# A change to a kernel

A Trainium2 kernel in Tile for eight cores. Each change is traced through the code before it is run; then its result is given, and at the end why.

## The inputs

From the reference program:

~~~python
kernel_name = 'mk_adj_preln_d2_adj_r2_b9e55c'
~~~

The reference program's inputs, by name, type and shape, before any split over the cores:

~~~text
x: bfloat16 [5120, 64]
adj: bfloat16 [5120, 5120]
L0_gnn_W_u: bfloat16 [64, 64]
L0_gnn_diag_u: bfloat16 [2048]
L0_gnn_par_u: bfloat16 [2]
L0_gnn_W_i: bfloat16 [64, 64]
L0_gnn_diag_i: bfloat16 [3072]
L0_gnn_par_i: bfloat16 [2]
L0_gnn_ln_gamma: bfloat16 [64]
L0_gnn_ln_beta: bfloat16 [64]
L1_gnn_W: bfloat16 [64, 128]
~~~

## The kernel

This version passes the check below.

~~~python
import concourse.bass as bass
from concourse import mybir
from concourse.masks import make_identity
BF = mybir.dt.bfloat16
F32 = mybir.dt.float32
ALU = mybir.AluOpType
ACTF = mybir.ActivationFunctionType
AX = mybir.AxisListType
GROUPS = [list(range(8))]
P = 128
NT = 40
EPS = 1e-5
def input_shard_spec():
    mesh = ("core_a", "core_b", "hbm")
    return {"adj": (None, mesh), "x": (mesh, None)}
def kernel(tc, ins, outs):
    nc = tc.nc
    adj, x, out = ins["adj"], ins["x"], outs[0]
    PE = mybir.EngineType.PE
    with (
        tc.sbuf_pool(name="sb", bufs=1) as sb,
        tc.sbuf_pool(name="wk", bufs=3) as wk,
        tc.psum_pool(name="ps", bufs=1) as ps,
    ):
        def bank(i, shape, dt, name):
            return ps.tile(shape, dt, offset=i * 2048, name=name)
        xo = sb.tile([P, 5, 64], BF, name="xo")
        nc.sync.dma_start(out=xo[:], in_=x.rearrange("(k p) f -> p k f", p=P))
        nat = sb.tile([P, NT, 640], BF, name="nat")
        src = adj.rearrange("(j p) n -> p j n", p=P)
        edges = [0, 1, 2, 4, 8, 12, 16, 20, 24, 28, 32, 36, 38, 40]
        for a, b in zip(edges, edges[1:]):
            nc.sync.dma_start(out=nat[:, a:b], in_=src[:, a:b])
        dg = sb.tile([NT, P], BF, name="dg")
        nc.scalar.dma_start(out=dg[0:16], in_=ins["L0_gnn_diag_u"].rearrange("(j p) -> j p", p=P))
        nc.scalar.dma_start(out=dg[16:40], in_=ins["L0_gnn_diag_i"].rearrange("(j p) -> j p", p=P))
        wui = sb.tile([P, 64], BF, name="wui")
        nc.scalar.dma_start(out=wui[0:64], in_=ins["L0_gnn_W_u"][:, :])
        nc.scalar.dma_start(out=wui[64:128], in_=ins["L0_gnn_W_i"][:, :])
        par = sb.tile([P, 2], BF, name="par")
        nc.scalar.dma_start(out=par[0:64], in_=ins["L0_gnn_par_u"][:].partition_broadcast(64))
        nc.scalar.dma_start(out=par[64:128], in_=ins["L0_gnn_par_i"][:].partition_broadcast(64))
        w1 = sb.tile([64, P], BF, name="w1")
        nc.scalar.dma_start(out=w1[:], in_=ins["L1_gnn_W"][:, :])
        gam = sb.tile([P, 64], BF, name="gam")
        nc.scalar.dma_start(out=gam[:], in_=ins["L0_gnn_ln_gamma"][:].partition_broadcast(P))
        bet = sb.tile([P, 64], BF, name="bet")
        nc.scalar.dma_start(out=bet[:], in_=ins["L0_gnn_ln_beta"][:].partition_broadcast(P))
        idb = sb.tile([P, P], BF, name="idb")
        make_identity(nc, idb[:])
        epst = sb.tile([P, 1], F32, name="epst")
        nc.vector.memset(epst[:], EPS)
        adjT = sb.tile([P, NT, 5, P], BF, name="adjT")
        eall = sb.tile([P, 8, 5, 64], BF, name="eall")
        rcv1 = [sb.tile([P, 8, 65], BF, name=f"rcv1_{b}") for b in range(5)]
        rcv2 = [sb.tile([P, 8, 64], BF, name=f"rcv2_{b}") for b in range(5)]
        fin = [sb.tile([P, 8, 64], BF, name=f"fin_{b}") for b in range(5)]
        pid = nc.vector.partition_id()
        with tc.manual_schedule(engines={PE}):
            setup = bank(1, [P, 1024], BF, "setup")
            nc.tensor.transpose(setup[:, 0:NT], dg[:], idb[0:NT, 0:NT])
            nc.tensor.transpose(setup[0:64, 64:128], w1[:, 0:64], idb[0:64, 0:64])
            nc.tensor.transpose(setup[0:64, 128:192], w1[:, 64:128], idb[0:64, 0:64])
            mu = sb.tile([P, 2, NT], F32, name="mu")
            nc.vector.memset(mu[:], 0.0)
            nc.vector.tensor_copy(mu[:, 0, 0:16], setup[:, 0:16])
            nc.vector.tensor_copy(mu[:, 1, 16:40], setup[:, 16:40])
            muo = sb.tile([P, 2, 5], F32, name="muo")
            nc.vector.tensor_copy(muo[:], mu[:, :, bass.ds(pid * 5, 5)])
            w1t = sb.tile([P, P], BF, name="w1t")
            nc.vector.memset(w1t[:], 0.0)
            nc.vector.tensor_copy(w1t[0:64, :], setup[0:64, 64:192])
            pp = sb.tile([P, 1], F32, name="pp")
            nc.vector.tensor_mul(pp[:], par[:, 0:1], par[:, 1:2])
            wf = sb.tile([P, 64], F32, name="wf")
            wsum = sb.tile([P, 1], F32, name="wsum")
            nc.vector.tensor_scalar(wf[:], wui[:], pp[:], None, ALU.mult)
            nc.vector.reduce_sum(wsum[:], wf[:], AX.X)
            nc.vector.tensor_scalar(wsum[:], wsum[:], 1.0 / 64, None, ALU.mult)
            wc = sb.tile([P, 64], BF, name="wc")
            nc.vector.tensor_scalar(wc[:], wf[:], wsum[:], None, ALU.subtract)
            def bc(ap):
                return ap.unsqueeze(2).to_broadcast([P, 5, 64])
            s0 = sb.tile([P, 5], F32, name="s0")
            nc.vector.reduce_sum(s0[:], xo[:], AX.X)
            nc.vector.tensor_scalar(s0[:], s0[:], 1.0 / 64, None, ALU.mult)
            xm = sb.tile([P, 5, 64], F32, name="xm")
            nc.vector.tensor_sub(xm[:], xo[:], bc(s0[:]))
            sq = sb.tile([P, 5, 64], F32, name="sq")
            nc.scalar.activation(sq[:], xm[:], ACTF.Square)
            v0 = sb.tile([P, 5], F32, name="v0")
            nc.vector.reduce_sum(v0[:], sq[:], AX.X)
            nc.scalar.activation(v0[:], v0[:], ACTF.Sqrt, bias=epst[:], scale=1.0 / 64)
            r0 = sb.tile([P, 5], F32, name="r0")
            nc.vector.reciprocal(r0[:], v0[:])
            ego = sb.tile([P, 5, 64], F32, name="ego")
            nc.vector.scalar_tensor_tensor(ego[:], xm[:], 0.0, bc(r0[:]), ALU.max, ALU.mult)
            hd = sb.tile([P, 5, 2, 64], BF, name="hd")
            for t in range(2):
                nc.vector.tensor_mul(hd[:, :, t, :], ego[:], bc(muo[:, t, :]))
            em0 = sb.tile([P, 5], F32, name="em0")
            nc.vector.reduce_sum(em0[:], ego[:], AX.X)
            nc.vector.tensor_scalar(em0[:], em0[:], 1.0 / 64, None, ALU.mult)
            egoc = sb.tile([P, 5, 64], F32, name="egoc")
            nc.vector.tensor_sub(egoc[:], ego[:], bc(em0[:]))
            base = sb.tile([P, 5, 64], F32, name="base")
            nc.gpsimd.tensor_add(base[:], ego[:], xo[:])
            nc.gpsimd.tensor_add(base[:], base[:], bet[:].unsqueeze(1).to_broadcast([P, 5, 64]))
            ta = bank(6, [P, 5, 64], F32, "ta")
            def trans(j):
                pt = bank(2 + j % 4, [P, 5, P], BF, f"pt{j}")
                for k in range(5):
                    nc.tensor.transpose(pt[:, k, :], nat[:, j, k * P:(k + 1) * P], idb[:])
                if j % 5 in (1, 3):
                    nc.scalar.copy(adjT[:, j], pt[:])
                else:
                    nc.vector.tensor_copy(adjT[:, j], pt[:])
            def stage_a(j):
                for k in range(5):
                    nc.tensor.matmul(
                        ta[:, k, :], lhsT=nat[:, j, k * P:(k + 1) * P], rhs=eall[:, j // 5, j % 5, :],
                        start=(j == 0 and k == 0), stop=(j == NT - 1), skip_group_check=True)
            for j in range(8):
                trans(j)
            eT = bank(7, [P, 5, P], BF, "eT")
            for k in range(5):
                nc.tensor.transpose(eT[:, k, :], hd[:, k].rearrange("p t f -> p (t f)"), idb[:])
            eTs = sb.tile([P, 5, P], BF, name="eTs")
            nc.vector.tensor_copy(eTs[:], eT[:])
            em = bank(0, [P, 5, 64], F32, "em")
            for k in range(5):
                nc.tensor.matmul(em[:, k, :], lhsT=eTs[:, k, :], rhs=wc[:], start=(k == 0), stop=True,
                                 skip_group_check=True)
            eo = sb.tile([P, 5, 64], BF, name="eo")
            nc.vector.tensor_add(eo[:], em[:], egoc[:])
            with tc.collective(replica_groups=GROUPS, shared_outs=[eall[:]], sems=1) as cc:
                inc = cc.remote_dma_broadcast_einops(
                    eall[:], eo[:], remote_sem=cc.sems[0], repeat="R p k f -> S p R k f")
                cc.wait_inc(cc.sems[0], inc, acquire=[eall[:]])
            na = 0
            for j in range(8, NT):
                trans(j)
                if j >= 16:
                    for _ in range(2):
                        if na < j:
                            stage_a(na)
                            na += 1
            while na < NT:
                stage_a(na)
                na += 1
            tb = sb.tile([P, 5, 65], BF, name="tb")
            nc.vector.memset(tb[:, :, 64:65], 1.0)
            nc.vector.tensor_copy(tb[:, :, 0:64], ta[:])
            x2 = sb.tile([P, 5, 64], F32, name="x2")
            y0 = sb.tile([P, 5, 64], F32, name="y0")
            rdeg = sb.tile([P, 5], F32, name="rdeg")
            u = sb.tile([P, 5, P], BF, name="u")
            nc.gpsimd.memset(u[:], 0.0)
            g = sb.tile([P, 5, 64], BF, name="g")
            y = sb.tile([P, 5, 64], BF, name="y")
            def stage_b(b):
                hs = sb.tile([P, 8, 65], BF, name=f"hs{b}")
                for half in range(2):
                    hp = bank(4 + 2 * (b % 2) + half, [P, 4, 65], F32, f"hp{b}_{half}")
                    for q in range(4):
                        j = 5 * (4 * half + q) + b
                        for k in range(5):
                            nc.tensor.matmul(hp[:, q, :], lhsT=adjT[:, j, k, :], rhs=tb[:, k, :],
                                             start=(q == 0 and k == 0), stop=(k == 4), skip_group_check=True)
                    if half:
                        nc.scalar.copy(hs[:, 4:8, :], hp[:])
                    else:
                        nc.vector.tensor_copy(hs[:, 0:4, :], hp[:])
                return hs
            def chunk_reduce(b):
                cb = bank(b % 3, [P, 512], F32, f"cb{b}")
                for s in range(8):
                    nc.tensor.matmul(cb[:, 0:65], lhsT=idb[:], rhs=rcv1[b][:, s, :], start=(s == 0), stop=(s == 7))
                return cb
            def chunk_ln(b, cb):
                st = wk.tile([P, 8], F32, name="st")
                junk = wk.tile([P, 64], F32, name="junk")
                nc.scalar.activation(junk[:], cb[:, 0:64], ACTF.Square, accum_out=st[:, 0:1])
                nc.scalar.activation(st[:, 1:2], st[:, 0:1], ACTF.Sqrt, bias=epst[:], scale=1.0 / 64)
                nc.vector.reciprocal(st[:, 2:3], st[:, 1:2])
                z = wk.tile([P, 64], F32, name="z")
                nc.vector.scalar_tensor_tensor(z[:], cb[:, 0:64], st[:, 2:3], gam[:], ALU.mult, ALU.mult)
                nc.vector.scalar_tensor_tensor(x2[:, b], z[:], 1.0, base[:, b], ALU.mult, ALU.add,
                                               accum_out=st[:, 3:4])
                nc.vector.tensor_scalar(st[:, 4:5], st[:, 3:4], -1.0 / 64, None, ALU.mult)
                nc.vector.tensor_scalar(u[:, b, 0:64], x2[:, b], st[:, 4:5], 0.0, ALU.add, ALU.max)
                junk2 = wk.tile([P, 64], F32, name="junk2")
                nc.scalar.activation(junk2[:], x2[:, b], ACTF.Square, bias=st[:, 4:5], accum_out=st[:, 5:6])
                nc.scalar.activation(st[:, 6:7], st[:, 5:6], ACTF.Sqrt, bias=epst[:], scale=1.0 / 64)
                nc.vector.reciprocal(st[:, 7:8], st[:, 6:7])
                nc.vector.tensor_scalar(rdeg[:, b:b + 1], cb[:, 64:65], 1.0, None, ALU.add)
                nc.vector.reciprocal(rdeg[:, b:b + 1], rdeg[:, b:b + 1])
                return st
            def chunk_t(b, cb):
                uT = cb[:, 256:320].bitcast(BF)
                nc.tensor.transpose(uT, u[:, b], idb[:])
                us = wk.tile([P, P], BF, name="us")
                nc.vector.tensor_copy(us[:], uT)
                return us
            def chunk_g(b, cb, us, st):
                nc.tensor.matmul(cb[:, 128:256], lhsT=us[:], rhs=w1t[:], start=True, stop=True)
                nc.scalar.activation(g[:, b], cb[:, 192:256], ACTF.Copy, scale=st[:, 7:8])
                nc.vector.scalar_tensor_tensor(y0[:, b], cb[:, 128:192], st[:, 7:8], x2[:, b], ALU.mult, ALU.add)
            acc = {}
            def stage_c(b, ks):
                if b not in acc:
                    acc[b] = bank(3 + b, [P, 8, 64], F32, f"acc{b}")
                for s in range(8):
                    j = 5 * s + b
                    for k in ks:
                        nc.tensor.matmul(acc[b][:, s, :], lhsT=adjT[:, j, k, :], rhs=g[:, k, :],
                                         start=(s == 0 and k == 0), stop=(k == 4), skip_group_check=True)
            with tc.collective(replica_groups=GROUPS, shared_outs=[r[:] for r in rcv1], sems=5) as cc:
                for b in range(5):
                    hs = stage_b(b)
                    inc = cc.remote_dma_broadcast_einops(
                        rcv1[b][:], hs[:], remote_sem=cc.sems[b], rearrange="R p S f -> S p R f")
                    cc.wait_inc(cc.sems[b], inc, acquire=[rcv1[b][:]])
            cbs, sts = {}, {}
            def chunk_all(b):
                cb = chunk_reduce(b)
                st = chunk_ln(b, cb)
                us = chunk_t(b, cb)
                chunk_g(b, cb, us, st)
            for b in range(4):
                chunk_all(b)
            for k in range(2):
                for b in range(5):
                    stage_c(b, [k])
            chunk_all(4)
            with tc.collective(replica_groups=GROUPS, shared_outs=[r[:] for r in rcv2], sems=5) as cc:
                for b in range(5):
                    stage_c(b, [2, 3, 4])
                    ns = sb.tile([P, 8, 64], BF, name=f"ns{b}")
                    nc.vector.tensor_copy(ns[:, 0:4], acc[b][:, 0:4])
                    nc.scalar.copy(ns[:, 4:8], acc[b][:, 4:8])
                    inc = cc.remote_dma_broadcast_einops(
                        rcv2[b][:], ns[:], remote_sem=cc.sems[b], rearrange="R p S f -> S p R f")
                    cc.wait_inc(cc.sems[b], inc, acquire=[rcv2[b][:]])
            with tc.collective(replica_groups=GROUPS, shared_outs=[r[:] for r in fin], sems=5) as cc:
                for b in range(5):
                    nr = bank(b % 3, [P, 64], F32, f"nr{b}")
                    for s in range(8):
                        nc.tensor.matmul(nr[:], lhsT=idb[:], rhs=rcv2[b][:, s, :], start=(s == 0), stop=(s == 7))
                    nc.vector.scalar_tensor_tensor(y[:, b], nr[:], rdeg[:, b:b + 1], y0[:, b], ALU.mult, ALU.add)
                    inc = cc.remote_dma_broadcast_einops(
                        fin[b][:], y[:, b], remote_sem=cc.sems[b], repeat="R p f -> S p R f")
                    cc.wait_inc(cc.sems[b], inc, acquire=[fin[b][:]])
            ov = out.rearrange("(r k p) f -> k p r f", k=5, p=P)
            for b in range(5):
                nc.sync.dma_start(out=ov[b], in_=fin[b][:])
~~~

## The check

Each version is built for the chip and then run in the instruction-level simulator with its race detector on. The run must end, and the outputs must be finite and agree with the reference within bounds. A version can fail by a data race, a semaphore race, a deadlock, NaN or inf, wrong values, a read of memory that it has not written, or a refusal by the build. The simulator fills memory that was never written with NaN and refuses most reads of bytes that still belong to an earlier tile. Tile gives a tile its slot at its first write; tiles of one tag take their slots in the order in which the code first writes them, while other ready work may be reordered; a deadlock over slots is found when the kernel is built.

## Change 1, to the kernel above

~~~diff
--- before.py
+++ after.py
@@ -10,13 +10,56 @@
 P = 128
 NT = 40
 EPS = 1e-5
+LAT = {("PE", "PE"): 0.0, ("DVE", "DVE"): 0.13, ("ACT", "ACT"): 0.05}
+class Plan:
+    def __init__(self):
+        self.ops = []
+    def op(self, engs, deps, fn, prio=0.0, ready=0.0, banks=None, frees=None):
+        o = dict(engs=engs, deps=[d for d in deps if d is not None], fn=fn, prio=prio, ready=ready,
+                 banks=banks, frees=frees, i=len(self.ops))
+        self.ops.append(o)
+        return o
+    def run(self, banks):
+        free = {"PE": 0.0, "DVE": 0.0, "ACT": 0.0}
+        pool = {b: 0.0 for b in banks}
+        left = list(self.ops)
+        while left:
+            best = None
+            for o in left:
+                if any("end" not in d for d in o["deps"]):
+                    continue
+                if o["banks"] and not pool:
+                    continue
+                for eng, dur in o["engs"]:
+                    t = max([o["ready"]] + [d["end"] + LAT.get((d["eng"], eng), 0.18 if eng != "NET" else 0.0)
+                                            for d in o["deps"]])
+                    if o["banks"]:
+                        t = max(t, min(pool.values()))
+                    t = max(t, free.get(eng, 0.0))
+                    flex = dur if len(o["engs"]) > 1 else 0.0
+                    key = (t + flex * 0.5, o["prio"], o["i"])
+                    if best is None or key < best[0]:
+                        best = (key, o, eng, t, dur)
+            _, o, eng, t, dur = best
+            o["eng"], o["start"], o["end"] = eng, t, t + dur
+            if eng in free:
+                free[eng] = t + dur
+            if o["banks"]:
+                b = min(pool, key=pool.get)
+                del pool[b]
+                o["bank"] = b
+            if o["frees"]:
+                pool[o["frees"]["bank"]] = t + dur + 0.18
+            left.remove(o)
+        for o in sorted(self.ops, key=lambda o: o["start"]):
+            o["fn"](o)
 def input_shard_spec():
     mesh = ("core_a", "core_b", "hbm")
     return {"adj": (None, mesh), "x": (mesh, None)}
 def kernel(tc, ins, outs):
     nc = tc.nc
     adj, x, out = ins["adj"], ins["x"], outs[0]
-    PE = mybir.EngineType.PE
+    ET = mybir.EngineType
     with (
         tc.sbuf_pool(name="sb", bufs=1) as sb,
         tc.sbuf_pool(name="wk", bufs=3) as wk,
@@ -24,233 +67,323 @@
     ):
         def bank(i, shape, dt, name):
             return ps.tile(shape, dt, offset=i * 2048, name=name)
+        pl = Plan()
+        V, S, T_ = nc.vector, nc.scalar, nc.tensor
+        dep = mybir.DependencyInfo(mybir.DependencyClass.Sync, mybir.DependencyReason.DATA)
         xo = sb.tile([P, 5, 64], BF, name="xo")
-        nc.sync.dma_start(out=xo[:], in_=x.rearrange("(k p) f -> p k f", p=P))
-        nat = sb.tile([P, NT, 640], BF, name="nat")
-        src = adj.rearrange("(j p) n -> p j n", p=P)
-        edges = [0, 1, 2, 4, 8, 12, 16, 20, 24, 28, 32, 36, 38, 40]
-        for a, b in zip(edges, edges[1:]):
-            nc.sync.dma_start(out=nat[:, a:b], in_=src[:, a:b])
-        dg = sb.tile([NT, P], BF, name="dg")
-        nc.scalar.dma_start(out=dg[0:16], in_=ins["L0_gnn_diag_u"].rearrange("(j p) -> j p", p=P))
-        nc.scalar.dma_start(out=dg[16:40], in_=ins["L0_gnn_diag_i"].rearrange("(j p) -> j p", p=P))
+        nc.sync.dma_start(out=xo[:], in_=x.rearrange("(p k) f -> p k f", p=P))
+        nat = sb.tile([P, 8, 5, 640], BF, name="nat")
+        src = adj.rearrange("(s p k) n -> p s k n", s=8, p=P)
+        def load(j):
+            return nc.sync.dma_start(out=nat[:, j // 5, j % 5], in_=src[:, j // 5, j % 5])
+        NE = 14
+        for j in range(NE):
+            load(j)
+        par = sb.tile([P, 2], BF, name="par")
         wui = sb.tile([P, 64], BF, name="wui")
-        nc.scalar.dma_start(out=wui[0:64], in_=ins["L0_gnn_W_u"][:, :])
-        nc.scalar.dma_start(out=wui[64:128], in_=ins["L0_gnn_W_i"][:, :])
-        par = sb.tile([P, 2], BF, name="par")
-        nc.scalar.dma_start(out=par[0:64], in_=ins["L0_gnn_par_u"][:].partition_broadcast(64))
-        nc.scalar.dma_start(out=par[64:128], in_=ins["L0_gnn_par_i"][:].partition_broadcast(64))
-        w1 = sb.tile([64, P], BF, name="w1")
-        nc.scalar.dma_start(out=w1[:], in_=ins["L1_gnn_W"][:, :])
-        gam = sb.tile([P, 64], BF, name="gam")
-        nc.scalar.dma_start(out=gam[:], in_=ins["L0_gnn_ln_gamma"][:].partition_broadcast(P))
-        bet = sb.tile([P, 64], BF, name="bet")
-        nc.scalar.dma_start(out=bet[:], in_=ins["L0_gnn_ln_beta"][:].partition_broadcast(P))
+        S.dma_start(out=par[0:64], in_=ins["L0_gnn_par_u"][:].partition_broadcast(64))
+        S.dma_start(out=par[64:128], in_=ins["L0_gnn_par_i"][:].partition_broadcast(64))
+        S.dma_start(out=wui[0:64], in_=ins["L0_gnn_W_u"][:, :])
+        S.dma_start(out=wui[64:128], in_=ins["L0_gnn_W_i"][:, :])
+        S.preload_act_table(ACTF.Sqrt)
+        dg = sb.tile([8, 640], BF, name="dg")
+        du, di = ins["L0_gnn_diag_u"], ins["L0_gnn_diag_i"]
+        nc.gpsimd.dma_start(out=dg[0:3, :], in_=du[0:1920].rearrange("(j p) -> j p", j=3))
+        nc.gpsimd.dma_start(out=dg[3:4, 0:128], in_=du[1920:2048].rearrange("(j p) -> j p", j=1))
+        nc.gpsimd.dma_start(out=dg[3:4, 128:640], in_=di[0:512].rearrange("(j p) -> j p", j=1))
+        nc.gpsimd.dma_start(out=dg[4:8, :], in_=di[512:3072].rearrange("(j p) -> j p", j=4))
         idb = sb.tile([P, P], BF, name="idb")
         make_identity(nc, idb[:])
+        mask = sb.tile([P, 2, 5, 8], F32, name="mask")
+        nc.gpsimd.memset(mask[:], 1.0)
+        nc.gpsimd.affine_select(out=mask[:, 0], in_=mask[:, 0], compare_op=ALU.is_gt, fill=0.0, base=2048,
+                                pattern=[[-1, 5], [-640, 8]], channel_multiplier=-5)
+        nc.gpsimd.affine_select(out=mask[:, 1], in_=mask[:, 1], compare_op=ALU.is_ge, fill=0.0, base=-2048,
+                                pattern=[[1, 5], [640, 8]], channel_multiplier=5)
+        w1 = sb.tile([64, P], BF, name="w1")
+        nc.gpsimd.dma_start(out=w1[:], in_=ins["L1_gnn_W"][:, :])
+        gam = sb.tile([P, 64], BF, name="gam")
+        nc.gpsimd.dma_start(out=gam[:], in_=ins["L0_gnn_ln_gamma"][:].partition_broadcast(P))
+        bet = sb.tile([P, 64], BF, name="bet")
+        nc.gpsimd.dma_start(out=bet[:], in_=ins["L0_gnn_ln_beta"][:].partition_broadcast(P))
+        w1t = sb.tile([P, P], BF, name="w1t")
+        nc.gpsimd.memset(w1t[:], 0.0)
+        tb = sb.tile([P, 5, 65], BF, name="tb")
+        nc.gpsimd.memset(tb[:, :, 64:65], 1.0)
+        u = sb.tile([P, 5, P], BF, name="u")
+        nc.gpsimd.memset(u[:], 0.0)
         epst = sb.tile([P, 1], F32, name="epst")
-        nc.vector.memset(epst[:], EPS)
+        V.memset(epst[:], EPS)
         adjT = sb.tile([P, NT, 5, P], BF, name="adjT")
         eall = sb.tile([P, 8, 5, 64], BF, name="eall")
         rcv1 = [sb.tile([P, 8, 65], BF, name=f"rcv1_{b}") for b in range(5)]
         rcv2 = [sb.tile([P, 8, 64], BF, name=f"rcv2_{b}") for b in range(5)]
         fin = [sb.tile([P, 8, 64], BF, name=f"fin_{b}") for b in range(5)]
-        pid = nc.vector.partition_id()
-        with tc.manual_schedule(engines={PE}):
-            setup = bank(1, [P, 1024], BF, "setup")
-            nc.tensor.transpose(setup[:, 0:NT], dg[:], idb[0:NT, 0:NT])
-            nc.tensor.transpose(setup[0:64, 64:128], w1[:, 0:64], idb[0:64, 0:64])
-            nc.tensor.transpose(setup[0:64, 128:192], w1[:, 64:128], idb[0:64, 0:64])
-            mu = sb.tile([P, 2, NT], F32, name="mu")
-            nc.vector.memset(mu[:], 0.0)
-            nc.vector.tensor_copy(mu[:, 0, 0:16], setup[:, 0:16])
-            nc.vector.tensor_copy(mu[:, 1, 16:40], setup[:, 16:40])
-            muo = sb.tile([P, 2, 5], F32, name="muo")
-            nc.vector.tensor_copy(muo[:], mu[:, :, bass.ds(pid * 5, 5)])
-            w1t = sb.tile([P, P], BF, name="w1t")
-            nc.vector.memset(w1t[:], 0.0)
-            nc.vector.tensor_copy(w1t[0:64, :], setup[0:64, 64:192])
-            pp = sb.tile([P, 1], F32, name="pp")
-            nc.vector.tensor_mul(pp[:], par[:, 0:1], par[:, 1:2])
-            wf = sb.tile([P, 64], F32, name="wf")
-            wsum = sb.tile([P, 1], F32, name="wsum")
-            nc.vector.tensor_scalar(wf[:], wui[:], pp[:], None, ALU.mult)
-            nc.vector.reduce_sum(wsum[:], wf[:], AX.X)
-            nc.vector.tensor_scalar(wsum[:], wsum[:], 1.0 / 64, None, ALU.mult)
-            wc = sb.tile([P, 64], BF, name="wc")
-            nc.vector.tensor_scalar(wc[:], wf[:], wsum[:], None, ALU.subtract)
+        pid = V.partition_id()
+        bufs = [eall, *rcv1, *rcv2, *fin]
+        with (
+            tc.manual_schedule(engines={ET.PE, ET.DVE, ET.Activation}),
+            tc.collective(replica_groups=GROUPS, shared_outs=[t[:] for t in bufs], sems=16) as cc,
+        ):
+            def send(dst, srct, sem, **kw):
+                inc = cc.remote_dma_broadcast_einops(dst, srct, remote_sem=cc.sems[sem], **kw)
+                cc.wait_inc(cc.sems[sem], inc, acquire=[dst])
+            def dve(dur, deps, fn, **kw):
+                return pl.op([("DVE", dur)], deps, lambda o: fn(), **kw)
+            def act(dur, deps, fn, **kw):
+                return pl.op([("ACT", dur)], deps, lambda o: fn(), **kw)
+            def pe(dur, deps, fn, **kw):
+                return pl.op([("PE", dur)], deps, lambda o: fn(), **kw)
+            def net(dur, deps, fn, **kw):
+                return pl.op([("NET", dur)], deps, lambda o: fn(), **kw)
             def bc(ap):
                 return ap.unsqueeze(2).to_broadcast([P, 5, 64])
-            s0 = sb.tile([P, 5], F32, name="s0")
-            nc.vector.reduce_sum(s0[:], xo[:], AX.X)
-            nc.vector.tensor_scalar(s0[:], s0[:], 1.0 / 64, None, ALU.mult)
+            pp = sb.tile([P, 1], F32, name="pp")
+            wf = sb.tile([P, 64], F32, name="wf")
+            wsum = sb.tile([P, 2], F32, name="wsum")
+            wc = sb.tile([P, 64], BF, name="wc")
+            w_1 = act(0.2, [], lambda: S.activation(pp[:], par[:, 0:1], ACTF.Copy, scale=par[:, 1:2]), ready=3.6)
+            w_2 = act(0.3, [w_1], lambda: S.activation(wf[:], wui[:], ACTF.Copy, scale=pp[:],
+                                                       accum_out=wsum[:, 0:1]), ready=4.2)
+            w_3 = act(0.2, [w_2], lambda: S.mul(wsum[:, 1:2], wsum[:, 0:1], -1.0 / 64))
+            w_4 = act(0.2, [w_3], lambda: S.activation(wc[:], wf[:], ACTF.Identity, bias=wsum[:, 1:2]))
+            setup = bank(0, [P, 1024], BF, "setup")
+            mu = sb.tile([P, 2, 5, 8], F32, name="mu")
+            muo = sb.tile([P, 2, 5], F32, name="muo")
+            dgT = setup[:, 0:40].rearrange("p (k r) -> p k r", k=5)
+            def f_dg():
+                for k in range(5):
+                    T_.transpose(dgT[:, k, :], dg[:].rearrange("r (p k) -> r k p", k=5)[:, k, :], idb[0:8, 0:8])
+            d_1 = pe(0.3, [], f_dg, ready=4.0)
+            d_2 = dve(0.15, [d_1], lambda: V.tensor_mul(
+                mu[:], mask[:], dgT.unsqueeze(1).to_broadcast([P, 2, 5, 8])))
+            d_3 = dve(0.1, [d_2], lambda: V.tensor_copy(muo[:], mu[:, :, :, bass.ds(pid, 1)].rearrange(
+                "p t k o -> p t (k o)")))
+            bs = sb.tile([P, 5, 6], F32, name="bs")
+            mv = sb.tile([P, 5, 2], F32, name="mv")
+            sd = sb.tile([P, 5], F32, name="sd")
+            r0 = sb.tile([P, 5], F32, name="r0")
             xm = sb.tile([P, 5, 64], F32, name="xm")
-            nc.vector.tensor_sub(xm[:], xo[:], bc(s0[:]))
-            sq = sb.tile([P, 5, 64], F32, name="sq")
-            nc.scalar.activation(sq[:], xm[:], ACTF.Square)
-            v0 = sb.tile([P, 5], F32, name="v0")
-            nc.vector.reduce_sum(v0[:], sq[:], AX.X)
-            nc.scalar.activation(v0[:], v0[:], ACTF.Sqrt, bias=epst[:], scale=1.0 / 64)
-            r0 = sb.tile([P, 5], F32, name="r0")
-            nc.vector.reciprocal(r0[:], v0[:])
+            rm = sb.tile([P, 2, 5], F32, name="rm")
+            hd = sb.tile([P, 2, 5, 64], BF, name="hd")
             ego = sb.tile([P, 5, 64], F32, name="ego")
-            nc.vector.scalar_tensor_tensor(ego[:], xm[:], 0.0, bc(r0[:]), ALU.max, ALU.mult)
-            hd = sb.tile([P, 5, 2, 64], BF, name="hd")
-            for t in range(2):
-                nc.vector.tensor_mul(hd[:, :, t, :], ego[:], bc(muo[:, t, :]))
             em0 = sb.tile([P, 5], F32, name="em0")
-            nc.vector.reduce_sum(em0[:], ego[:], AX.X)
-            nc.vector.tensor_scalar(em0[:], em0[:], 1.0 / 64, None, ALU.mult)
             egoc = sb.tile([P, 5, 64], F32, name="egoc")
-            nc.vector.tensor_sub(egoc[:], ego[:], bc(em0[:]))
+            def f_bs():
+                for k in range(5):
+                    V.bn_stats(bs[:, k, :], xo[:, k, :])
+            def f_ba():
+                for k in range(5):
+                    V.bn_aggr(mv[:, k, :], bs[:, k, :])
+            def f_hd():
+                V.scalar_tensor_tensor(
+                    hd[:], xm[:].unsqueeze(1).to_broadcast([P, 2, 5, 64]), 0.0,
+                    rm[:].unsqueeze(3).to_broadcast([P, 2, 5, 64]), ALU.max, ALU.mult)
+            l_1 = dve(0.65, [], f_bs, ready=2.3, prio=-9)
+            l_2 = dve(0.4, [l_1], f_ba, prio=-9)
+            l_3 = act(0.2, [l_2], lambda: S.activation(sd[:], mv[:, :, 1], ACTF.Sqrt, bias=epst[:]), prio=-9)
+            l_4 = dve(0.4, [l_2], lambda: V.tensor_sub(xm[:], xo[:], bc(mv[:, :, 0])), prio=-9)
+            l_5 = dve(0.1, [l_3], lambda: V.reciprocal(r0[:], sd[:]), prio=-9)
+            l_6 = dve(0.1, [l_5, d_3], lambda: V.tensor_mul(
+                rm[:], muo[:], r0[:].unsqueeze(1).to_broadcast([P, 2, 5])), prio=-9)
+            l_7 = dve(0.75, [l_6, l_4], f_hd, prio=-9)
+            l_8 = dve(0.4, [l_5, l_4], lambda: V.scalar_tensor_tensor(
+                ego[:], xm[:], 0.0, bc(r0[:]), ALU.max, ALU.mult), prio=-5)
+            l_9 = dve(0.4, [l_8], lambda: V.reduce_sum(em0[:], ego[:], AX.X), prio=-5)
+            l_10 = dve(0.4, [l_9], lambda: V.scalar_tensor_tensor(
+                egoc[:], bc(em0[:]), -1.0 / 64, ego[:], ALU.mult, ALU.add), prio=-5)
+            eT = bank(7, [P, 5, P], BF, "eT")
+            eTs = sb.tile([P, 5, P], BF, name="eTs")
+            eo = sb.tile([P, 5, 64], BF, name="eo")
+            em = bank(0, [P, 5, 64], F32, "em")
+            def f_eT():
+                for k in range(5):
+                    T_.transpose(eT[:, k, :], hd[:, :, k, :], idb[:])
+            def f_em():
+                for k in range(5):
+                    T_.matmul(em[:, k, :], lhsT=eTs[:, k, :], rhs=wc[:], start=(k == 0), stop=True,
+                              skip_group_check=True)
+            st_eo = {}
+            def f_eo():
+                st_eo["i"] = V.tensor_add(eo[:], em[:], egoc[:])
+            def f_eg():
+                send(eall[:], eo[:], 15, repeat="R p k f -> S p R k f")
+                for j in range(NE, NT):
+                    ld = load(j)
+                    if j == NE:
+                        tc.add_manual_dep(ld.ins, st_eo["i"].ins.name, dep,
+                                          reason="the gather takes the DMA engines first")
+            e_1 = pe(0.3, [l_7], f_eT, prio=-9)
+            e_2 = [dve(0.25, [e_1], lambda: V.tensor_copy(eTs[:, 0:3], eT[:, 0:3]), prio=-9),
+                   act(0.27, [e_1], lambda: S.copy(eTs[:, 3:5], eT[:, 3:5]), prio=-9)]
+            e_3 = pe(0.2, [*e_2, w_4, d_2], f_em, prio=-9)
+            e_4 = dve(0.4, [e_3, l_10], f_eo, prio=-9)
+            e_5 = net(2.75, [e_4], f_eg)
+            ta = bank(6, [P, 5, 64], F32, "ta")
+            def arrive(j):
+                return 2.75 + 0.497 * j + (1.9 if j >= NE else 0.0)
+            ptile = {}
+            def f_t(o, j):
+                pt = ptile[j] = bank(o["bank"], [P, 5, P], BF, f"pt{j}")
+                for k in range(5):
+                    T_.transpose(pt[:, k, :], nat[:, j // 5, j % 5, k * P:(k + 1) * P], idb[:])
+            def f_tc(o, j):
+                if o["eng"] == "DVE":
+                    V.tensor_copy(adjT[:, j], ptile[j][:])
+                else:
+                    S.copy(adjT[:, j], ptile[j][:])
+            na = [0]
+            def f_a(j):
+                for k in range(5):
+                    T_.matmul(ta[:, k, :], lhsT=nat[:, j // 5, j % 5, k * P:(k + 1) * P], rhs=eall[:, j // 5, j % 5, :],
+                              start=(na[0] == 0 and k == 0), stop=(na[0] == NT - 1), skip_group_check=True)
+                na[0] += 1
+            evac, a_ops = {}, []
+            for j in range(NT):
+                t_op = pl.op([("PE", 0.31)], [], lambda o, j=j: f_t(o, j), ready=arrive(j), banks=True,
+                             prio=50 + (10 if j % 5 == 4 else 0))
+                evac[j] = pl.op([("DVE", 0.4), ("ACT", 0.58)], [t_op], lambda o, j=j: f_tc(o, j), prio=10, frees=t_op)
+                a_ops.append(pe(0.16, [e_5], lambda j=j: f_a(j), ready=arrive(j), prio=20))
             base = sb.tile([P, 5, 64], F32, name="base")
-            nc.gpsimd.tensor_add(base[:], ego[:], xo[:])
-            nc.gpsimd.tensor_add(base[:], base[:], bet[:].unsqueeze(1).to_broadcast([P, 5, 64]))
-            ta = bank(6, [P, 5, 64], F32, "ta")
-            def trans(j):
-                pt = bank(2 + j % 4, [P, 5, P], BF, f"pt{j}")
-                for k in range(5):
-                    nc.tensor.transpose(pt[:, k, :], nat[:, j, k * P:(k + 1) * P], idb[:])
-                if j % 5 in (1, 3):
-                    nc.scalar.copy(adjT[:, j], pt[:])
-                else:
-                    nc.vector.tensor_copy(adjT[:, j], pt[:])
-            def stage_a(j):
-                for k in range(5):
-                    nc.tensor.matmul(
-                        ta[:, k, :], lhsT=nat[:, j, k * P:(k + 1) * P], rhs=eall[:, j // 5, j % 5, :],
-                        start=(j == 0 and k == 0), stop=(j == NT - 1), skip_group_check=True)
-            for j in range(8):
-                trans(j)
-            eT = bank(7, [P, 5, P], BF, "eT")
-            for k in range(5):
-                nc.tensor.transpose(eT[:, k, :], hd[:, k].rearrange("p t f -> p (t f)"), idb[:])
-            eTs = sb.tile([P, 5, P], BF, name="eTs")
-            nc.vector.tensor_copy(eTs[:], eT[:])
-            em = bank(0, [P, 5, 64], F32, "em")
-            for k in range(5):
-                nc.tensor.matmul(em[:, k, :], lhsT=eTs[:, k, :], rhs=wc[:], start=(k == 0), stop=True,
-                                 skip_group_check=True)
-            eo = sb.tile([P, 5, 64], BF, name="eo")
-            nc.vector.tensor_add(eo[:], em[:], egoc[:])
-            with tc.collective(replica_groups=GROUPS, shared_outs=[eall[:]], sems=1) as cc:
-                inc = cc.remote_dma_broadcast_einops(
-                    eall[:], eo[:], remote_sem=cc.sems[0], repeat="R p k f -> S p R k f")
-                cc.wait_inc(cc.sems[0], inc, acquire=[eall[:]])
-            na = 0
-            for j in range(8, NT):
-                trans(j)
-                if j >= 16:
-                    for _ in range(2):
-                        if na < j:
-                            stage_a(na)
-                            na += 1
-            while na < NT:
-                stage_a(na)
-                na += 1
-            tb = sb.tile([P, 5, 65], BF, name="tb")
-            nc.vector.memset(tb[:, :, 64:65], 1.0)
-            nc.vector.tensor_copy(tb[:, :, 0:64], ta[:])
+            def f_base():
+                nc.gpsimd.tensor_add(base[:], ego[:], xo[:])
+                nc.gpsimd.tensor_add(base[:], base[:], bet[:].unsqueeze(1).to_broadcast([P, 5, 64]))
+            def f_w1():
+                T_.transpose(eT[0:64, 0, 0:64], w1[:, 0:64], idb[0:64, 0:64])
+                T_.transpose(eT[0:64, 0, 64:128], w1[:, 64:128], idb[0:64, 0:64])
+            net(0.0, [l_8, e_5], f_base)
+            q_1 = pe(0.1, [e_5], f_w1, prio=15)
+            q_2 = act(0.2, [q_1], lambda: S.copy(w1t[0:64, :], eT[0:64, 0, :]), prio=12)
+            t_1 = [dve(0.26, a_ops, lambda: V.tensor_copy(tb[:, 0:3, 0:64], ta[:, 0:3]), prio=-5),
+                   act(0.16, a_ops, lambda: S.copy(tb[:, 3:5, 0:64], ta[:, 3:5]), prio=-5)]
             x2 = sb.tile([P, 5, 64], F32, name="x2")
             y0 = sb.tile([P, 5, 64], F32, name="y0")
             rdeg = sb.tile([P, 5], F32, name="rdeg")
-            u = sb.tile([P, 5, P], BF, name="u")
-            nc.gpsimd.memset(u[:], 0.0)
             g = sb.tile([P, 5, 64], BF, name="g")
             y = sb.tile([P, 5, 64], BF, name="y")
-            def stage_b(b):
-                hs = sb.tile([P, 8, 65], BF, name=f"hs{b}")
-                for half in range(2):
-                    hp = bank(4 + 2 * (b % 2) + half, [P, 4, 65], F32, f"hp{b}_{half}")
-                    for q in range(4):
-                        j = 5 * (4 * half + q) + b
-                        for k in range(5):
-                            nc.tensor.matmul(hp[:, q, :], lhsT=adjT[:, j, k, :], rhs=tb[:, k, :],
-                                             start=(q == 0 and k == 0), stop=(k == 4), skip_group_check=True)
-                    if half:
-                        nc.scalar.copy(hs[:, 4:8, :], hp[:])
-                    else:
-                        nc.vector.tensor_copy(hs[:, 0:4, :], hp[:])
-                return hs
-            def chunk_reduce(b):
-                cb = bank(b % 3, [P, 512], F32, f"cb{b}")
+            hps, hss = {}, {}
+            def f_b(b, s):
+                half, q = divmod(s, 4)
+                if q == 0:
+                    hps[b, half] = bank((7, 6, 4, 5)[(2 * b + half) % 4], [P, 4, 65], F32, f"hp{b}_{half}")
+                for k in range(5):
+                    T_.matmul(hps[b, half][:, q, :], lhsT=adjT[:, 5 * s + b, k, :], rhs=tb[:, k, :],
+                              start=(q == 0 and k == 0), stop=(k == 4), skip_group_check=True)
+            def f_hs(b, half):
+                if half == 0:
+                    hss[b] = sb.tile([P, 8, 65], BF, name=f"hs{b}")
+                    V.tensor_copy(hss[b][:, 0:4, :], hps[b, 0][:])
+                else:
+                    S.copy(hss[b][:, 4:8, :], hps[b, 1][:])
+            def f_bsend(b):
+                send(rcv1[b][:], hss[b][:], b, rearrange="R p S f -> S p R f")
+            bn, b_units, b_evac = {}, [], {}
+            for b in range(5):
+                units = []
                 for s in range(8):
-                    nc.tensor.matmul(cb[:, 0:65], lhsT=idb[:], rhs=rcv1[b][:, s, :], start=(s == 0), stop=(s == 7))
-                return cb
-            def chunk_ln(b, cb):
-                st = wk.tile([P, 8], F32, name="st")
+                    d = [*t_1, evac[5 * s + b]]
+                    if b >= 2:
+                        d.append(b_evac[b - 2, s // 4])
+                    units.append(pe(0.165, d, lambda b=b, s=s: f_b(b, s), prio=100 + b))
+                b_evac[b, 0] = dve(0.34, units[0:4], lambda b=b: f_hs(b, 0), prio=-4)
+                b_evac[b, 1] = act(0.27, units[4:8], lambda b=b: f_hs(b, 1), prio=-4)
+                bn[b] = net(1.7, [b_evac[b, 0], b_evac[b, 1]], lambda b=b: f_bsend(b))
+                b_units += units
+            cbs, sts, uss, zs = {}, {}, {}, {}
+            def f_r(b):
+                cb = cbs[b] = bank(b % 3, [P, 512], F32, f"cb{b}")
+                sts[b] = sb.tile([P, 24], F32, name=f"st{b}")
+                zs[b] = sb.tile([P, 64], F32, name=f"z{b}")
+                uss[b] = sb.tile([P, P], BF, name=f"us{b}")
+                for s in range(8):
+                    T_.matmul(cb[:, 0:65], lhsT=idb[:], rhs=rcv1[b][:, s, :], start=(s == 0), stop=(s == 7))
+            def f_sq(b):
                 junk = wk.tile([P, 64], F32, name="junk")
-                nc.scalar.activation(junk[:], cb[:, 0:64], ACTF.Square, accum_out=st[:, 0:1])
-                nc.scalar.activation(st[:, 1:2], st[:, 0:1], ACTF.Sqrt, bias=epst[:], scale=1.0 / 64)
-                nc.vector.reciprocal(st[:, 2:3], st[:, 1:2])
-                z = wk.tile([P, 64], F32, name="z")
-                nc.vector.scalar_tensor_tensor(z[:], cb[:, 0:64], st[:, 2:3], gam[:], ALU.mult, ALU.mult)
-                nc.vector.scalar_tensor_tensor(x2[:, b], z[:], 1.0, base[:, b], ALU.mult, ALU.add,
-                                               accum_out=st[:, 3:4])
-                nc.vector.tensor_scalar(st[:, 4:5], st[:, 3:4], -1.0 / 64, None, ALU.mult)
-                nc.vector.tensor_scalar(u[:, b, 0:64], x2[:, b], st[:, 4:5], 0.0, ALU.add, ALU.max)
-                junk2 = wk.tile([P, 64], F32, name="junk2")
-                nc.scalar.activation(junk2[:], x2[:, b], ACTF.Square, bias=st[:, 4:5], accum_out=st[:, 5:6])
-                nc.scalar.activation(st[:, 6:7], st[:, 5:6], ACTF.Sqrt, bias=epst[:], scale=1.0 / 64)
-                nc.vector.reciprocal(st[:, 7:8], st[:, 6:7])
-                nc.vector.tensor_scalar(rdeg[:, b:b + 1], cb[:, 64:65], 1.0, None, ALU.add)
-                nc.vector.reciprocal(rdeg[:, b:b + 1], rdeg[:, b:b + 1])
-                return st
-            def chunk_t(b, cb):
-                uT = cb[:, 256:320].bitcast(BF)
-                nc.tensor.transpose(uT, u[:, b], idb[:])
-                us = wk.tile([P, P], BF, name="us")
-                nc.vector.tensor_copy(us[:], uT)
-                return us
-            def chunk_g(b, cb, us, st):
-                nc.tensor.matmul(cb[:, 128:256], lhsT=us[:], rhs=w1t[:], start=True, stop=True)
-                nc.scalar.activation(g[:, b], cb[:, 192:256], ACTF.Copy, scale=st[:, 7:8])
-                nc.vector.scalar_tensor_tensor(y0[:, b], cb[:, 128:192], st[:, 7:8], x2[:, b], ALU.mult, ALU.add)
-            acc = {}
-            def stage_c(b, ks):
+                S.activation(junk[:], cbs[b][:, 0:64], ACTF.Square, accum_out=sts[b][:, 0:1])
+            def f_sd(b):
+                S.activation(sts[b][:, 1:2], sts[b][:, 0:1], ACTF.Sqrt, bias=epst[:], scale=1.0 / 64)
+            def f_z(b):
+                V.scalar_tensor_tensor(zs[b][:], cbs[b][:, 0:64], sts[b][:, 2:3], gam[:], ALU.mult, ALU.mult)
+            def f_x2(b):
+                V.tensor_add(x2[:, b], zs[b][:], base[:, b])
+            def f_sd2(b):
+                S.activation(sts[b][:, 12:13], sts[b][:, 11:12], ACTF.Sqrt, bias=epst[:])
+            def f_u(b):
+                V.tensor_scalar(u[:, b, 0:64], x2[:, b], sts[b][:, 10:11], 0.0, ALU.subtract, ALU.max)
+            def f_uT(b):
+                T_.transpose(cbs[b][:, 256:320].bitcast(BF), u[:, b], idb[:])
+            def f_us(b):
+                V.tensor_copy(uss[b][:], cbs[b][:, 256:320].bitcast(BF))
+            def f_g(b):
+                T_.matmul(cbs[b][:, 128:256], lhsT=uss[b][:], rhs=w1t[:], start=True, stop=True)
+            def f_gs(b):
+                V.tensor_scalar(g[:, b], cbs[b][:, 192:256], sts[b][:, 13:14], None, ALU.mult)
+            def f_y0(b):
+                V.scalar_tensor_tensor(y0[:, b], cbs[b][:, 128:192], sts[b][:, 13:14], x2[:, b], ALU.mult, ALU.add)
+            def f_rd(b):
+                V.tensor_scalar(sts[b][:, 14:15], cbs[b][:, 64:65], 1.0, None, ALU.add)
+                V.reciprocal(rdeg[:, b:b + 1], sts[b][:, 14:15])
+            gs, done = {}, {}
+            for b in range(5):
+                r = pe(0.27, [bn[b], *done.get(b - 3, [])], lambda b=b: f_r(b), prio=10 + b)
+                a1 = act(0.2, [r], lambda b=b: f_sq(b), prio=b)
+                a2 = act(0.2, [a1], lambda b=b: f_sd(b), prio=b)
+                a3 = dve(0.07, [a2], lambda b=b: V.reciprocal(sts[b][:, 2:3], sts[b][:, 1:2]), prio=b)
+                a4 = dve(0.2, [a3], lambda b=b: f_z(b), prio=b)
+                a5 = dve(0.14, [a4], lambda b=b: f_x2(b), prio=b)
+                a6 = dve(0.13, [a5], lambda b=b: V.bn_stats(sts[b][:, 4:10], x2[:, b]), prio=b)
+                a7 = dve(0.07, [a6], lambda b=b: V.bn_aggr(sts[b][:, 10:12], sts[b][:, 4:10]), prio=b)
+                a8 = act(0.2, [a7], lambda b=b: f_sd2(b), prio=b)
+                a9 = dve(0.16, [a7], lambda b=b: f_u(b), prio=b)
+                a10 = pe(0.07, [a9], lambda b=b: f_uT(b), prio=b)
+                a11 = dve(0.13, [a10], lambda b=b: f_us(b), prio=b)
+                a12 = dve(0.07, [a8], lambda b=b: V.reciprocal(sts[b][:, 13:14], sts[b][:, 12:13]), prio=b)
+                a13 = pe(0.07, [a11, q_2], lambda b=b: f_g(b), prio=b)
+                gs[b] = dve(0.13, [a13, a12], lambda b=b: f_gs(b), prio=b)
+                a15 = dve(0.2, [a13, a12], lambda b=b: f_y0(b), prio=30 + b)
+                a16 = dve(0.27, [r], lambda b=b: f_rd(b), prio=40 + b)
+                done[b] = [gs[b], a15, a16]
+            acc, nss = {}, {}
+            def f_c(b, k, s):
                 if b not in acc:
                     acc[b] = bank(3 + b, [P, 8, 64], F32, f"acc{b}")
+                T_.matmul(acc[b][:, s, :], lhsT=adjT[:, 5 * s + b, k, :], rhs=g[:, k, :],
+                          start=(s == 0 and k == 0), stop=(k == 4), skip_group_check=True)
+            def f_ns(b, half):
+                if half == 0:
+                    V.tensor_copy(nss[b][:, 0:4], acc[b][:, 0:4])
+                else:
+                    S.copy(nss[b][:, 4:8], acc[b][:, 4:8])
+            def f_csend(b):
+                send(rcv2[b][:], nss[b][:], 5 + b, rearrange="R p S f -> S p R f")
+            order = [(b, k) for k in range(3) for b in range(5)] + [(0, 3), (1, 3), (2, 3), (0, 4), (1, 4), (2, 4)]
+            order += [(3, 3), (3, 4), (4, 3), (4, 4)]
+            c_units = {b: [] for b in range(5)}
+            for n, (b, k) in enumerate(order):
+                prev = c_units[b][-8:]
                 for s in range(8):
-                    j = 5 * s + b
-                    for k in ks:
-                        nc.tensor.matmul(acc[b][:, s, :], lhsT=adjT[:, j, k, :], rhs=g[:, k, :],
-                                         start=(s == 0 and k == 0), stop=(k == 4), skip_group_check=True)
-            with tc.collective(replica_groups=GROUPS, shared_outs=[r[:] for r in rcv1], sems=5) as cc:
-                for b in range(5):
-                    hs = stage_b(b)
-                    inc = cc.remote_dma_broadcast_einops(
-                        rcv1[b][:], hs[:], remote_sem=cc.sems[b], rearrange="R p S f -> S p R f")
-                    cc.wait_inc(cc.sems[b], inc, acquire=[rcv1[b][:]])
-            cbs, sts = {}, {}
-            def chunk_all(b):
-                cb = chunk_reduce(b)
-                st = chunk_ln(b, cb)
-                us = chunk_t(b, cb)
-                chunk_g(b, cb, us, st)
-            for b in range(4):
-                chunk_all(b)
-            for k in range(2):
-                for b in range(5):
-                    stage_c(b, [k])
-            chunk_all(4)
-            with tc.collective(replica_groups=GROUPS, shared_outs=[r[:] for r in rcv2], sems=5) as cc:
-                for b in range(5):
-                    stage_c(b, [2, 3, 4])
-                    ns = sb.tile([P, 8, 64], BF, name=f"ns{b}")
-                    nc.vector.tensor_copy(ns[:, 0:4], acc[b][:, 0:4])
-                    nc.scalar.copy(ns[:, 4:8], acc[b][:, 4:8])
-                    inc = cc.remote_dma_broadcast_einops(
-                        rcv2[b][:], ns[:], remote_sem=cc.sems[b], rearrange="R p S f -> S p R f")
-                    cc.wait_inc(cc.sems[b], inc, acquire=[rcv2[b][:]])
-            with tc.collective(replica_groups=GROUPS, shared_outs=[r[:] for r in fin], sems=5) as cc:
-                for b in range(5):
-                    nr = bank(b % 3, [P, 64], F32, f"nr{b}")
-                    for s in range(8):
-                        nc.tensor.matmul(nr[:], lhsT=idb[:], rhs=rcv2[b][:, s, :], start=(s == 0), stop=(s == 7))
-                    nc.vector.scalar_tensor_tensor(y[:, b], nr[:], rdeg[:, b:b + 1], y0[:, b], ALU.mult, ALU.add)
-                    inc = cc.remote_dma_broadcast_einops(
-                        fin[b][:], y[:, b], remote_sem=cc.sems[b], repeat="R p f -> S p R f")
-                    cc.wait_inc(cc.sems[b], inc, acquire=[fin[b][:]])
-            ov = out.rearrange("(r k p) f -> k p r f", k=5, p=P)
+                    d = [gs[k], *([prev[s]] if k else [*b_units, *b_evac.values()])]
+                    c_units[b].append(pe(0.033, d, lambda b=b, k=k, s=s: f_c(b, k, s), prio=200 + n))
+            ov = out.rearrange("(r p k) f -> k p r f", r=8, p=P)
             for b in range(5):
+                nss[b] = sb.tile([P, 8, 64], BF, name=f"ns{b}")
+            nrs = {}
+            def f_nr(b):
+                nrs[b] = bank(b % 3, [P, 64], F32, f"nr{b}")
+                for s in range(8):
+                    T_.matmul(nrs[b][:], lhsT=idb[:], rhs=rcv2[b][:, s, :], start=(s == 0), stop=(s == 7))
+            def f_y(b):
+                V.scalar_tensor_tensor(y[:, b], nrs[b][:], rdeg[:, b:b + 1], y0[:, b], ALU.mult, ALU.add)
+            def f_out(b):
+                send(fin[b][:], y[:, b], 10 + b, repeat="R p f -> S p R f")
                 nc.sync.dma_start(out=ov[b], in_=fin[b][:])
+            ys = {}
+            for b in range(5):
+                e1 = dve(0.34, c_units[b], lambda b=b: f_ns(b, 0), prio=-3)
+                e2 = act(0.27, c_units[b], lambda b=b: f_ns(b, 1), prio=-3)
+                n1 = net(1.7, [e1, e2], lambda b=b: f_csend(b))
+                n2 = pe(0.27, [n1, *done[b], *done[3 if b == 0 else 4 if b == 1 else 4], *ys.get(b - 3, [])],
+                        lambda b=b: f_nr(b), prio=10 + b)
+                ys[b] = [dve(0.2, [n2], lambda b=b: f_y(b), prio=-2)]
+                net(1.7, ys[b], lambda b=b: f_out(b))
+            pl.run([1, 2, 3, 4, 5])
~~~

### Trace

1. The hunks in order.
 - A `Plan` class that list-schedules PE/DVE/ACT/NET closures and emits them sorted by `start`.
 - Loads: `xo` as `"(p k) f -> p k f"`, `nat` as [P,8,5,640] from `"(s p k) n -> p s k n"`; 14 early loads, the rest after the gather.
 - Parameters: `dg` is now [8,640]; `mask` comes from two affine selects; `tb`, `u`, `w1t` memsets move to GPSIMD.
 - One collective with 16 semaphores, manual order on PE, DVE and ACT.
 - LN0 through bn_stats; `hd` is now [P,2,5,64].
 - Pooled banks 1–5 for `pt`; `setup`/`em` bank 0, `ta` 6, `eT` 7.
 - Stage B on banks 7,6,4,5; chunks on `b % 3`; stage C on `3 + b`; `nr` on `b % 3`; output as `"(r p k) f -> k p r f"`.

2. Is `dg` fully written? Rows 0–2 take 1920 values of `du`; row 3 takes 128 of `du` and 512 of `di`; rows 4–7 take 2560 of `di`. That is 5120 values, 8 × 640. `dgT[p,k,r]` is node 640r+5p+k. The mask `2048-5p-k-640r > 0` selects users and its complement items. `muo` picks r = pid, so `muo[p,t,k]` belongs to own node 5p+k, as `xo[p,k]` does.

3. Semaphores: the gather uses 15, stage B 0–4, stage C 5–9, the final sends 10–14. Each is sent on once and waited on once. Every destination buffer is distinct and none is refilled within the collective. No increment from one send can satisfy another's wait.

4. PSUM handovers.
 - Bank 0: `em` follows `d_2`, the reader of `setup`; `e_3` lists `d_2`. `cb0` comes after the stage B sends, far later than `e_4`.
 - Bank 7: `f_w1` rewrites part of `eT` after `e_5`, so after both copies of `e_2`. `hp0_0` takes bank 7 after `t_1`; `q_2` has no such edge. Could `q_2` be emitted later? It is ready just after the gather, and being single-engine has no `flex` penalty, whereas `t_1` needs the last adjacency tile at 2.75+0.497·39+1.9 = 24.03. It comes earlier.
 - Bank 6: `hp0_1` follows `t_1`, which reads `ta`.

5. Banks 4 and 5 for `hp1_*`: the units list only their own tile's `evac`, not every pooled tile's. On the last tile, `a39` runs at about 24.03, and `t39` and its copy follow it. Stage B for b=0 can begin about 24.8 at the earliest and takes 8 × 0.165 = 1.32, so b=1 reaches bank 4 at 26.1 or later. Transposes have priority 50 or 60 ahead of 101, and pooled tiles are freed by then. For b=2 and above, `b_evac[b - 2, s // 4]` is listed; b=2 reuses 7 and 6, b=3 reuses 4 and 5.

6. Later banks. `cb3` and `cb4` list `done[0]` and `done[1]`. `acc` (3–7) lists all `b_units` and `b_evac`. `nr0` on bank 0 lists `done[3]`; `nr1` on bank 1 lists `done[4]`; `nr2` lists `done[2]`; `nr3` and `nr4` list `ys`. Each previous user's last readers precede. In each bank the matmul groups run one after another except where columns share one start flag (`acc`: start only at s=0,k=0; the k=0 trip for s=0 is first emitted, the other slots overwrite with bits clear). The Trainium skill's PSUM page gives that behaviour for disjoint columns after one `first_mm`. `ta` uses the `na` counter, so start falls on whichever tile is emitted first; that closes the reordering question.

7. First reads. `tb[:, :, 64:65]`, `u[64:128]` columns and the lower half of `w1t` are written by GPSIMD memsets. `sts` columns 0–2 and 4–14 are each written before use: 4:10 by bn_stats, 10:12 by bn_aggr, 12 and 13 by `f_sd2` and the reciprocal. `base` is emitted at the gather's end, before any `f_x2`.

8. Legality. GPSIMD touches only SBUF here. `d_2` has one PSUM input. `hd[:, :, k, :]` as a transpose operand has two free dims of 2 × 64, partition from dim 0. `scale=par[:, 1:2]` is a bf16 pointer on ScalarE; the Trainium skill does not say that this is refused. SBUF: `nat` and `adjT` take 51,200 bytes each as before.

9. Now the index layout through stages A and B. Rows of `nat[:, s, k]` are nodes 640s+5p+k, and `eall[:, s, k]` holds the same nodes, since `eo[p,k]` is own node 5p+k. Columns are untouched by the rearrange: `nat[:, j // 5, j % 5, k * P:(k + 1) * P]` is local column 128k+p. So `ta[p,k]` is column 128k+p. `adjT[:, j, k, :]` has partition = column 128k+p; stage B contracts it with `tb[:, k, :]`, also column 128k+p. Consistent. The result's rows are 640s+5p+b, and after the exchange `cb` for b is own node 5p+b, matching `base[:, b]`.

10. Does stage C agree too? `rhs=g[:, k, :]` is produced from `x2[:, k]`, hence own node 5p+k. `lhsT=adjT[:, 5 * s + b, k, :]` contracts over column 128k+p. For k=0, p=1: the weight is column 1, the value is node 5. For k=2, p=64: the weight is column 320, the value node 322. For k=4, p=127: column 639 and node 639, agreeing by chance. The adjacency columns are the nodes whose `g` is aggregated: in the earlier code `x` was `"(k p) f -> p k f"`, so `g[p,k]` was node 128k+p and matched the column. No line permutes columns or reshuffles `g` between `f_gs` and `f_c`. The neighbour sum therefore multiplies almost every weight by another node's feature row.

11. Does anything undo it? `f_ns`, the exchange, `f_nr` and `f_y` act on rows only; the output rearrange puts rows back as (r p k). The term `nr * rdeg` is a degree-weighted mean over permuted nodes. It is finite and wrong. How large the error is depends on the adjacency's density and the check's bounds, which are not printed: a sparse graph gives a large difference, whereas a dense one averages much of it away.

12. Weighing: semaphores, banks and first writes close on the quoted edges. The one fault found is certain on every schedule: rows of `g` moved to 5p+k while the contraction columns stayed at 128k+p. The forecast is finite but wrong outputs, with the reservation that averaging could hide the error within the bounds.

Verdict before the run: it gives wrong values (chance of passing: 27 in 100).

### Result

The version was refused by the build.

~~~text
AssertionError: matmul: the stationary operand (lhsT) lowers to [[640, 128], [320, 2], [1, 64]], which must be a [K, M] pattern with exactly one free dimension (got 3 dims including the partition dim); slice or rearrange lhsT so its free dims merge (the compiler back end: "RHS AP can only have one free dimension")
~~~

## Trying a fix

The message names a stationary operand of [[640, 128], [320, 2], [1, 64]]. A transpose passes its input as lhsT. `hd` is `[P, 2, 5, 64]`: 640 elements a partition, 320 from one `t` to the next, 64 contiguous. So `hd[:, :, k, :]` in `f_eT` leaves two free dimensions that cannot merge, where one is allowed. The new `hd` layout set it off. A repair can place `t` and `f` side by side for each `k`; `[P, 5, 2, 64]` does, and `f_hd` writes it in two halves. Step 10's mismatch is independent and hidden behind the refusal: `g[:, k]` holds node 5p+k, the contraction column is 128k+p. Taking columns 5p+k in both `f_t` and `f_a` mends it, keeps the new row layout, and leaves one free dimension of step 5.

~~~diff
--- before.py
+++ after.py
@@ -166,5 +166,5 @@
             xm = sb.tile([P, 5, 64], F32, name="xm")
             rm = sb.tile([P, 2, 5], F32, name="rm")
-            hd = sb.tile([P, 2, 5, 64], BF, name="hd")
+            hd = sb.tile([P, 5, 2, 64], BF, name="hd")
             ego = sb.tile([P, 5, 64], F32, name="ego")
             em0 = sb.tile([P, 5], F32, name="em0")
@@ -177,7 +177,7 @@
                     V.bn_aggr(mv[:, k, :], bs[:, k, :])
             def f_hd():
-                V.scalar_tensor_tensor(
-                    hd[:], xm[:].unsqueeze(1).to_broadcast([P, 2, 5, 64]), 0.0,
-                    rm[:].unsqueeze(3).to_broadcast([P, 2, 5, 64]), ALU.max, ALU.mult)
+                for t in range(2):
+                    V.scalar_tensor_tensor(
+                        hd[:, :, t, :], xm[:], 0.0, bc(rm[:, t, :]), ALU.max, ALU.mult)
             l_1 = dve(0.65, [], f_bs, ready=2.3, prio=-9)
             l_2 = dve(0.4, [l_1], f_ba, prio=-9)
@@ -199,5 +199,5 @@
             def f_eT():
                 for k in range(5):
-                    T_.transpose(eT[:, k, :], hd[:, :, k, :], idb[:])
+                    T_.transpose(eT[:, k, :], hd[:, k].rearrange("p t f -> p (t f)"), idb[:])
             def f_em():
                 for k in range(5):
@@ -227,5 +227,6 @@
                 pt = ptile[j] = bank(o["bank"], [P, 5, P], BF, f"pt{j}")
                 for k in range(5):
-                    T_.transpose(pt[:, k, :], nat[:, j // 5, j % 5, k * P:(k + 1) * P], idb[:])
+                    T_.transpose(pt[:, k, :], nat[:, j // 5, j % 5, :].rearrange(
+                        "p (q k) -> p k q", k=5)[:, k, :], idb[:])
             def f_tc(o, j):
                 if o["eng"] == "DVE":
@@ -236,5 +237,6 @@
             def f_a(j):
                 for k in range(5):
-                    T_.matmul(ta[:, k, :], lhsT=nat[:, j // 5, j % 5, k * P:(k + 1) * P], rhs=eall[:, j // 5, j % 5, :],
+                    T_.matmul(ta[:, k, :], lhsT=nat[:, j // 5, j % 5, :].rearrange(
+                        "p (q k) -> p k q", k=5)[:, k, :], rhs=eall[:, j // 5, j % 5, :],
                               start=(na[0] == 0 and k == 0), stop=(na[0] == NT - 1), skip_group_check=True)
                 na[0] += 1
~~~

Each `hd` operand now merges to one run of 128, and each `nat` operand has one free dimension of 128 at step 5, the form `dg` already uses. Stages A, B and C then share column 5p+k with `g`. Tile sizes stay the same. The remaining risk lies in code that the refusal stopped short of: the manual dependency of the late loads, the single collective with 16 semaphores, and the bank handovers in planned order. Chance of passing: 70 in 100.

The patched version stopped with an error in the simulator.

~~~text
concourse.bass_interp.WorkerFailure: Worker process crashed during simulation: 1 (exit code 1), 2 (exit code 1), 3 (exit code 1), 4 (exit code 1), 5 (exit code 1), 6 (exit code 1), 7 (exit code 1), 8 (exit code 1)
Worker 1 raised AssertionError: InstActivation's scale access pattern must be float32, not bfloat16
(The other workers' errors are in this exception's `raised`, and on stderr.)
~~~

### A second try, on top of the first

The first try's cause held: all eight cores now reach the simulator, so the operand refusal is gone, and it hid another fault. Worker 1 reports that an activation's scale access pattern must be float32, not bfloat16; the other workers' errors are not shown. `par` is a `BF` tile, and the closure of `w_1` passes `par[:, 1:2]` as `scale`. Change 1 set this off by turning `V.tensor_mul(pp[:], par[:, 0:1], par[:, 1:2])`, where both were tensor inputs, into an activation. Step 8 looked at this operand and let it pass. The product must form without a bf16 scale. The vector multiply supplies that, and `pp` stays float32 for `w_2`. The other pointer operands, `pp`, `wsum`, `epst`, `rdeg` and the `sts` columns, are already `F32`.

~~~diff
--- before.py
+++ after.py
@@ -143,5 +143,5 @@
             wsum = sb.tile([P, 2], F32, name="wsum")
             wc = sb.tile([P, 64], BF, name="wc")
-            w_1 = act(0.2, [], lambda: S.activation(pp[:], par[:, 0:1], ACTF.Copy, scale=par[:, 1:2]), ready=3.6)
+            w_1 = dve(0.1, [], lambda: V.tensor_mul(pp[:], par[:, 0:1], par[:, 1:2]), ready=3.6)
             w_2 = act(0.3, [w_1], lambda: S.activation(wf[:], wui[:], ACTF.Copy, scale=pp[:],
                                                        accum_out=wsum[:, 0:1]), ready=4.2)
~~~

The multiply is the form that the passing kernel used on the same two columns, and `w_2` keeps its dependency, so no bf16 pointer scale remains. The plan gains one 0.1 entry on the vector engine and loses one 0.2 entry on the scalar engine near 3.6, long before the bank handovers of stage B. The rest of the simulated run is still unseen: bank handovers in planned order, exchanges and values could hold another fault. Chance of passing: 74 in 100.

The patched version passed the check.

The run bears out both operand faults: the refusal went with try 1, the scale error with try 2, and the run ended within bounds, though not on a chip. The patch cures them. It gives up the single `f_hd` instruction, and `pp` is no longer formed on ScalarE but on VectorE. The column change was never run alone, so step 10's mismatch is not proven by a run. Try 2 misquotes the earlier line: it read `nc.vector.tensor_mul(pp[:], par[:, 0:1], par[:, 1:2])`.

## Why change 1 failed

The Trainium skill's TensorE page gives a transpose as `out = in.T @ identity` and a matmul as `lhsT.T @ rhs`, so a transpose's data is the stationary operand. That it must have exactly one free dimension comes from the build's message. Before the change, `hd[:, k].rearrange("p t f -> p (t f)")` on a [P, 5, 2, 64] tile met it.

The second rule comes from the simulator's message: an activation's scale operand must be float32. Before the change, `par` entered only a vector multiply, as two tensor inputs.

On a chip. The build refuses this version, so no program exists and nothing reaches a chip.

The trace in hindsight. Step 8 went wrong twice. It accepted "`hd[:, :, k, :]` as a transpose operand has two free dims of 2 × 64, partition from dim 0", as if a stationary operand could take several free dimensions. Writing out the steps, and noticing that the diff removed the merging rearrange, would have shown that the new slice cannot merge. It also accepted `scale=par[:, 1:2]` as a bf16 pointer on ScalarE. The passing kernel had no activation with a bf16 scale, so nothing there vouched for it. Step 1 has a slip without effect on the result: the memset of `u` did not move to GPSIMD, since the earlier kernel already had `nc.gpsimd.memset(u[:], 0.0)`.

The forecast of wrong values came from steps 9 to 11: node order 5p+k for `g` against columns 128k+p. That reading holds in the printed code, and the numbers in step 10 recount correctly, but it was not run by itself, because the build stops first. The patched version takes columns 5p+k in both `f_t` and `f_a`, in slices with one free dimension of step 5, and so does not have this mismatch.

To carry over. When a change reorders a tile's dimensions, write out the step and count of each slice used as a matmul's lhsT or as the data of a TensorE transpose: its free dimensions must merge into one, as this build's message requires of lhsT. When it passes a tile as an activation's scale, check that the tile is float32.
